# A change to a kernel

A Trainium2 kernel in raw Bass. Each change is traced through the code before it is run; then its result is given, and at the end why.

## The inputs

From the reference program:

~~~python
kernel_name = 'mk_flamingo_gated_d2_seqx_r8_1c8099'
~~~

The reference program's inputs, by name, type and shape:

~~~text
x: float32 [8, 128, 128]
ctx_1024: float32 [8, 128, 128]
mask_BxS2_bf0: bool [8, 128]
g_xattn: float32 [2]
g_ffn: float32 [2]
L0_xattn_Wq: float32 [128, 1024]
L0_xattn_Wk: float32 [128, 1024]
L0_xattn_Wv: float32 [128, 1024]
L0_xattn_Wo: float32 [1024, 128]
L0_xattn_bo: float32 [128]
L0_ffn_gate_w: float32 [12, 128]
L0_ffn_expert_bias: float32 [12]
L0_ffn_w1: float32 [8, 256, 128]
L0_ffn_w2: float32 [8, 128, 256]
L1_xattn_Wq: float32 [128, 128]
L1_xattn_bq: float32 [128]
L1_xattn_Wk: float32 [128, 128]
L1_xattn_bk: float32 [128]
L1_xattn_Wv: float32 [128, 128]
L1_xattn_bv: float32 [128]
L1_xattn_Wo: float32 [128, 128]
L1_xattn_bo: float32 [128]
L1_ffn_router_w: float32 [128, 8]
L1_ffn_router_b: float32 [8]
L1_ffn_routed_w1: float32 [8, 128, 64]
L1_ffn_routed_w3: float32 [8, 128, 64]
L1_ffn_routed_w2: float32 [8, 64, 128]
L1_ffn_shared_w1: float32 [2, 128, 64]
L1_ffn_shared_w3: float32 [2, 128, 64]
L1_ffn_shared_w2: float32 [2, 64, 128]
~~~

## The kernel

This version passes the check below. Parts that the changes do not touch are left out, as marked.

~~~python
import math
from contextlib import ExitStack
import numpy as np
import concourse.bass as bass
from concourse import mybir
F32 = mybir.dt.float32
F32R = mybir.dt.float32r
BF16 = mybir.dt.bfloat16
U8 = mybir.dt.uint8
ALU = mybir.AluOpType
ACT = mybir.ActivationFunctionType
X = mybir.AxisListType.X
P = 128
B = 8
T = B * P
HALF = T // 2
HB = B // 2
H4 = 4
G = 4
DH0 = 64
SCALE0 = DH0 ** -0.5
DH1 = 8
SCALE1 = DH1 ** -0.5
E0, E0F = 12, 8
E1, E1S = 8, 10
F1 = 64
C1 = E1S * F1 // P
STEPS = 2 * G
UNITS = 2 * STEPS
N0 = 2 * E0F
N1 = 2 * C1
MASKED = -float(2 ** 100)
EPS = 1e-5
def pair1(n):
    return (n % C1 - 1) % C1
def ring_order():
    uses = [("k", 0, 0), ("k", 0, 1), ("t", 0, 0), ("v", 0, 0), ("q", 0, 0), ("q", 0, 1), ("v", 0, 1)]
    for u in range(UNITS):
        s = u // 2 + 1
        if s < STEPS:
            uses += ([("k", s, 0), ("q", s, 0), ("k", s, 1)] if u % 2 == 0 else
                     [("q", s, 1), ("v", s, 0), ("v", s, 1)])
        uses += {4: [("t", 0, 1)], 12: [("t", 1, 0)], 13: [("l", 0, 0)], 14: [("k1", 0), ("k1", 1)],
                 15: [("v1", 0), ("v1", 1)]}.get(u, [])
        uses += {8: [("y0", 0, 0)], 9: [("y0", 0, 1)]}.get(u, [])
    for n in range(N0):
        uses += {0: [("y0", 1, 0)], 1: [("y0", 1, 1)], 5: [("t", 1, 1)], 6: [("l", 0, 1)], 10: [("t", 2, 0)],
                 11: [("q1", 0)]}.get(n, [])
    for b in range(B + 1):
        if b < B:
            uses.append(("m", b))
        uses += {0: [("t", 2, 1)], 1: [("q1", 1)], 5: [("y1", 0, 0), ("y1", 0, 1)], 7: [("t", 3, 0)],
                 B: [("l", 1, 0)]}.get(b, [])
        if b:
            uses.append(("o", b - 1))
    uses += [("y1", 1, 0), ("y1", 1, 1), ("g", 0), ("t", 3, 1)]
    for n in range(1, N1):
        if pair1(n) < C1 - 1:
            uses.append(("b", n))
        uses += {2: [("l", 1, 1)], 4: [("g", 1)]}.get(n, [])
    return uses
RING = ring_order()
USE = {name: k for k, name in enumerate(RING)}
AREAS = [("s", 0, 0), ("s", 0, 1)]
for seq in range(B):
    AREAS += [("s", seq + 1, 0), ("s", seq + 1, 1)] if seq + 1 < B else []
    AREAS += [("t", seq, 0), ("t", seq, 1)]
AREA = {name: k for k, name in enumerate(AREAS)}
def build(nc, x, ctxT, mask, g_x, g_f, w0, wo0, bo0, gw0, gb0, f0w1, f0w2,
          wqk1, bqk1, wv1, bv1, wo1, bo1, gw1, gb1, f1w13, f1w2,
          ident, causal, k_rows, zeros, col_sel, pairs, rev0, rev1, out):
    with ExitStack() as ctx:
        def sb(name, shape, dt=F32):
            return ctx.enter_context(nc.sbuf_tensor(name, shape, dt))
        def sem(name):
            return ctx.enter_context(nc.semaphore(name))
# ... lines 77 to 90 left out
        maskb = sb("maskb", [P, B, P], BF16)
        warm_sb = sb("warm_sb", [P, 512], BF16)
        row_of = sb("row_of", [P, 2, 32])
        tanh_g = sb("tanh_g", [P, 4])
# ... lines 95 to 110 left out
        q1s = arena_r[:, 0:4 * T].rearrange("p (i t) -> p i t", i=4)
# ... lines 112 to 119 left out
        PT = sb("PT", [P, 2, H4, P])
# ... lines 121 to 123 left out
        R = sb("R", [P, 2 * P])
# ... lines 125 to 133 left out
        q1_hi = sb("q1_hi", [P, HALF], F32R)
        q1_lo = sb("q1_lo", [P, HALF], F32R)
        v1f = sb("v1f", [P, B, P])
        NM = sb("NM", [P, P])
# ... lines 138 to 153 left out
        f1_hi, f1_lo = f1_r[:, 0], f1_r[:, 1]
        k1_hi, k1_lo = f1_r[:, 0, 0:T], f1_r[:, 1, 0:T]
        f1_w2 = sb("f1_w2", [P, C1, P])
        hid = sb("hid", [P, 2, 2, HALF])
        row_dram = nc.dram_tensor("row_dram", (2, P, T), F32, kind="Internal").ap()
        k_dram = nc.dram_tensor("k_dram", (16, 24, T), F32, kind="Internal").ap()
        q_dram = nc.dram_tensor("q_dram", (2, 16, 24, HALF), F32, kind="Internal").ap()
        SP, TP, OC, MB = (ctx.enter_context(nc.psum_tensor(n, [P, 2, 512], F32)) for n in ("SP", "TP", "OC", "MB"))
        SLOT = [SP, TP, OC]
        def half(h):
            return slice(HALF * h, HALF * (h + 1))
        def seqs(h):
            return slice(HB * h, HB * (h + 1))
        def batch(b):
            return slice(P * b, P * (b + 1))
        def by_seq(ap):
            return ap.rearrange("p (b k) -> p b k", b=HB)
        def nth(n, h):
            return 2 * n + h + 1
        def area(*name):
            return AREA[name] % 3, AREA[name] // 3
        in_x = [sem("in_x0"), sem("in_x1")]
        in_ctx = [sem("in_ctx0"), sem("in_ctx1")]
        in_id, in_mask, in_misc, in_r0, in_f0, in_f0w2, in_wo, in_w1, in_wv1, in_r1, in_f1, in_f1w2 = (
            sem(n) for n in ("in_id", "in_mask", "in_misc", "in_r0", "in_f0", "in_f0w2", "in_wo", "in_w1", "in_wv1",
                             "in_r1", "in_f1", "in_f1w2"))
        in_rows = sem("in_rows")
        in_w0 = [sem("in_w0a"), sem("in_w0b")]
        consts, ctx_hi, ctx_lo, mask_done, tanh_done, bog_done, bqk_done = (
            sem(n) for n in ("consts", "ctx_hi", "ctx_lo", "mask_done", "tanh_done", "bog_done", "bqk_done"))
        w_first = sem("w_first")
        w_hi, w_lo, f0_his, f0_los, f1_his, f1_los, w1_his, w1_los = (
            sem(n) for n in ("w_hi", "w_lo", "f0_his", "f0_los", "f1_his", "f1_los", "w1_his", "w1_los"))
        full = [sem("full0"), sem("full1")]
        logit_in = sem("logit_in")
        q_ready, k_ready, v_ready = sem("q_ready"), sem("k_ready"), sem("v_ready")
        scores, masked, maxed, shifted, turned, expd, o_full, o_sum, o_done = (
            sem(n) for n in ("scores", "masked", "maxed", "shifted", "turned", "expd", "o_full", "o_sum", "o_done"))
        stat, rstds, normed_, hi_, lo_, flat_, biased, res = (
            sem(n) for n in ("stat", "rstd", "xn", "xhi", "xlo", "xflat", "biased", "res"))
        diff, ediff, gated = ([sem(f"{n}{i}") for i in range(2)] for n in ("diff", "ediff", "gated"))
        h_full, hid_done, y_full, added = (sem(n) for n in ("h_full", "hid_done", "y_full", "added"))
        k1_his, k1_los, v1_done, v1_clear, v1_pad, k_moved = (
            sem(n) for n in ("k1_his", "k1_los", "v1_done", "v1_clear", "v1_pad", "k_moved"))
        warm_set = sem("warm_set")
        row_made, row_sent, row_moved = sem("row_made"), sem("row_sent"), sem("row_moved")
        k_sent, q_sent = sem("k_sent"), [sem("q_sent0"), sem("q_sent1")]
        q1_his, q1_los = sem("q1_his"), sem("q1_los")
        q_moved = [sem("q_moved0"), sem("q_moved1")]
        slot_full = [sem(f"slot_full{i}") for i in range(3)]
        maxed1, shifted1, expd1, o_sum1, o_done1 = (
            sem(n) for n in ("maxed1", "shifted1", "expd1", "o_sum1", "o_done1"))
        gate_hi, gate_lo, pairs_done, in_pairs = sem("gate_hi"), sem("gate_lo"), sem("pairs_done"), sem("in_pairs")
        h1_full, silu1, up1, y1_full = (sem(n) for n in ("h1_full", "silu1", "up1", "y1_full"))
        fin, stored = sem("fin"), sem("stored")
        order = {e: [sem(f"{e}_order"), 0] for e in ("dve", "pool")}
        def link(eng, name, ins):
            c = order[name]
            c[1] += 1
            ins.then_inc(c[0], 1)
            eng.wait_ge(c[0], c[1])
        def ring(name):
            return MB[:, USE[name] % 2, :]
        def wait_full(eng, name):
            eng.wait_ge(full[USE[name] % 2], USE[name] // 2 + 1)
        def ring_read(kind, a, b=0):
            return {"k": (k_ready, 2 * a + b + 1), "q": (q_ready, 2 * a + b + 1), "v": (v_ready, 2 * a + b + 1),
                    "t": (flat_, nth(a // 2, b)) if a % 2 else (lo_, nth(a, b)), "l": (logit_in, nth(a, b)),
                    "y0": (res, 2 * a + b + 1), "y1": (res, 4 + 2 * a + b + 1),
                    "k1": (k1_los, a + 1), "v1": (v1_done, a + 1), "q1": (q1_los, a + 1),
                    "m": (shifted1, a + 1), "o": (o_done1, a + 1), "g": (gate_lo, a + 1),
                    "b": (up1, 2 * a + 2)}[kind]
        def area_read(kind, b, j):
            return (maxed1 if kind == "s" else expd1), 2 * b + j + 1
        block = ctx.enter_context(nc.Block())
        @block.sync
        def _(sp):
            def spread(dst, src, n, s):
                sp.dma_start(dst, src.rearrange("(a t) -> a t", a=1).to_broadcast([P, n])).then_inc(s, 16)
            xt = x.rearrange("b t d -> t b d")
            sp.dma_start(x_sb[:, seqs(0), :], xt[:, seqs(0), :]).then_inc(in_x[0], 16)
# ... lines 235 to 238 left out
            sp.dma_start(x_sb[:, seqs(1), :], xt[:, seqs(1), :]).then_inc(in_x[1], 16)
            sp.dma_start(ctx_f[:, half(1)], ctxT[:, half(1)]).then_inc(in_ctx[1], 16)
            sp.dma_start(w0_raw[:, 1], w0[1]).then_inc(in_w0[1], 16)
            sp.dma_start(k_rows_sb[:], k_rows).then_inc(in_rows, 16)
# ... lines 243 to 245 left out
            spread(bo_sb[:, 1], bo1, P, in_misc)
            for g in range(2, G):
                sp.wait_ge(*((w_first, 2) if g == 2 else (w_lo, 2)))
                sp.dma_start(w0_raw[:, g % 2], w0[g]).then_inc(in_w0[g % 2], 16)
            sp.dma_start(wo_sb[:], wo0.rearrange("c p n -> p c n")).then_inc(in_wo, 16)
            sp.dma_start(gw_sb[0][:], gw0).then_inc(in_r0, 16)
            spread(gb_sb[0][:], gb0, E0, in_r0)
            spread(rev_sb[0][:], rev0, E0, in_r0)
            sp.dma_start(ew_raw[:].rearrange("p (e n) -> p e n", e=E0F), f0w1.rearrange("e p n -> p e n")
                         ).then_inc(in_f0, 16)
            sp.dma_start(f0_w2[:].rearrange("p e c n -> p e (c n)"), f0w2.rearrange("e p n -> p e n")
                         ).then_inc(in_f0w2, 16)
            sp.dma_start(w1_raw[:], wqk1).then_inc(in_w1, 16)
            sp.dma_start(bqk_raw[:], bqk1).then_inc(in_w1, 16)
            sp.dma_start(wv1_sb[:], wv1).then_inc(in_wv1, 16)
            spread(bv1_sb[:], bv1, P, in_wv1)
            sp.dma_start(wo1_sb[:], wo1).then_inc(in_wv1, 16)
            spread(col_sel_sb[:].rearrange("p i n -> p (i n)"), col_sel, 4 * P, in_wv1)
            sp.dma_start(gw_sb[1][:], gw1).then_inc(in_r1, 16)
            spread(gb_sb[1][:], gb1, E1, in_r1)
            spread(rev_sb[1][:], rev1, E1, in_r1)
            def split_heads(dram, hi, lo, parts, sent):
                for c in range(3):
                    sp.dma_start(dram[:, DH1 * c:DH1 * (c + 1), :], (hi, lo)[parts[c]].bitcast(F32)).then_inc(sent, 16)
                sp.wait_ge(sent, 48)
            def place_heads(dst, dram, tok, moved):
                for j in range(4):
                    sp.dma_start(dst[32 * j:32 * j + 24, :, tok].bitcast(F32),
                                 dram.rearrange("(j i) r t -> j r i t", j=4)[j]).then_inc(moved, 16)
            sp.wait_ge(row_made, 2)
            for n in range(2):
                sp.dma_start(row_dram[n], f1_r[:, n, 0:T].bitcast(F32)).then_inc(row_sent, 16)
            sp.wait_ge(row_sent, 32)
            wait_full(sp, ("v", STEPS - 1, 1))
            for n, dst in enumerate((k1s, q1s)):
                for j in range(4):
                    sp.dma_start(dst[32 * j + 24:32 * j + 32].bitcast(F32),
                                 row_dram[n].rearrange("(j i r) t -> j r i t", j=4, i=4)[j]).then_inc(row_moved, 16)
            sp.wait_ge(scores, UNITS)
            spread(v1pad.rearrange("p b i n -> p (b i n)"), zeros, 4 * T, v1_clear)
            sp.wait_ge(k1_los, 2)
            split_heads(k_dram, k1_hi, k1_lo, (0, 1, 0), k_sent)
            place_heads(k1s, k_dram, slice(0, T), k_moved)
            sp.wait_ge(f0_los, 4)
            sp.dma_start(ew_raw[:, 0:2 * P * C1].rearrange("p (e n) -> p e n", e=C1), f1w13.rearrange("e p n -> p e n")
                         ).then_inc(in_f1, 16)
            sp.wait_ge(v1_done, 2)
            sp.dma_start(pair_raw, pairs).then_inc(in_pairs, 16)
            sp.dma_start(f1_w2[:], f1w2.rearrange("e p n -> p e n")).then_inc(in_f1w2, 16)
            for h in range(2):
                sp.wait_ge(q1_los, h + 1)
                split_heads(q_dram[h], q1_hi[:], q1_lo[:], (0, 0, 1), q_sent[h])
                place_heads(q1s, q_dram[h], half(h), q_moved[h])
            ot = out.rearrange("b t d -> t b d")
            for k in range(4):
                sp.wait_ge(fin, k + 1)
                sp.dma_start(ot[:, 2 * k:2 * k + 2, :], xn[:, 2 * k:2 * k + 2, :]).then_inc(stored, 16)
            sp.wait_ge(stored, 64)
        @block.gpsimd
        def _(pool):
            g = nc.gpsimd
            def const(dst, value):
                g.memset(dst, value).then_inc(consts, 1)
            def rstd_of(n, h):
                pool.wait_ge(stat, nth(n, h))
                if n == h == 0:
                    pool.wait_ge(consts, 1)
                link(pool, "pool", g.tensor_scalar(var_eps[:, seqs(h)], mv[:, seqs(h), 1], EPS, None, ALU.add))
                g.tensor_tensor(rstd[:, seqs(h)], var_eps[:, seqs(h)], neg_half[:, seqs(h)], ALU.pow
                                ).then_inc(rstds, 1)
            def split_w0(gr, part):
                sl = slice(0, 512) if part == 0 else slice(512, 768)
                pool.wait_ge(w_hi, 2 * gr + part + 1)
                g.tensor_tensor(w0_lo[:, gr, sl], w0_raw[:, gr % 2, sl], w0_hi[:, gr, sl].bitcast(F32), ALU.subtract
                                ).then_inc(w_lo, 1)
            def split_f0(piece):
                sl = slice(512 * piece, 512 * (piece + 1))
                pool.wait_ge(f0_his, piece + 1)
                g.tensor_tensor(f0_lo[:, sl], ew_raw[:, sl], f0_hi[:, sl].bitcast(F32), ALU.subtract
                                ).then_inc(f0_los, 1)
            def split_f1(piece):
                sl = slice(320 * piece, 320 * (piece + 1))
                pool.wait_ge(f1_his, piece + 1)
                g.tensor_tensor(f1_lo[:, sl], ew_raw[:, sl], f1_hi[:, sl].bitcast(F32), ALU.subtract
                                ).then_inc(f1_los, 1)
            def add_bias(n, h):
                pool.wait_ge(normed_, HB * nth(n, h))
                pool.wait_ge(bog_done, 2)
                g.tensor_tensor(x_sb[:, seqs(h), :], x_sb[:, seqs(h), :],
                                bog[:, n // 2].unsqueeze(1).to_broadcast([P, HB, P]), ALU.add).then_inc(biased, 1)
            def shift(u, b):
                pool.wait_ge(maxed, 2 * u + b + 1)
                g.tensor_tensor(S_sb[:, b], S_sb[:, b], nmax[:, b].unsqueeze(2).to_broadcast([P, H4, P]), ALU.add
                                ).then_inc(shifted, 1)
            def best_difference(n, h):
                pool.wait_ge(diff[n], h + 1)
                g.tensor_tensor(rs[:, 3, :], euler[:], rs[:, 2, :], ALU.pow).then_inc(ediff[n], 1)
            g.memset(warm_sb[:], 0.0).then_inc(warm_set, 1)
            const(neg_half[:], -0.5)
            g.memset(k1_lo.bitcast(F32), 0.0).then_inc(row_made, 1)
            rstd_of(0, 0)
            const(euler[:], math.e)
# ... lines 348 to 378 left out
        def _(act):
            sc = nc.scalar
            def split_ctx(h):
                act.wait_ge(in_ctx[h], 16)
                sc.activation(ctxT_hi[:, half(h)], ctx_f[:, half(h)], ACT.Copy).then_inc(ctx_hi, 1)
            def split_w0(gr, part):
                sl = slice(0, 512) if part == 0 else slice(512, 768)
                act.wait_ge(in_w0[gr % 2], 16 * (gr // 2 + 1))
                sc.activation(w0_hi[:, gr, sl], w0_raw[:, gr % 2, sl], ACT.Copy).then_inc(w_hi, 1)
            def split_f0(piece):
                sl = slice(512 * piece, 512 * (piece + 1))
                act.wait_ge(in_f0, 16)
                sc.activation(f0_hi[:, sl], ew_raw[:, sl], ACT.Copy).then_inc(f0_his, 1)
            def split_f1(piece):
                sl = slice(320 * piece, 320 * (piece + 1))
                act.wait_ge(in_f1, 16)
                if piece == 0:
                    act.wait_ge(k_sent, 48)
                sc.activation(f1_hi[:, sl], ew_raw[:, sl], ACT.Copy).then_inc(f1_his, 1)
            def split_w1(j):
                sl = slice(P * j, P * (j + 1))
                act.wait_ge(in_w1, 32)
                sc.activation(w1_hi[:, sl], w1_raw[:, sl], ACT.Copy, scale=SCALE1 if j == 0 else 1.0
                              ).then_inc(w1_his, 1)
            def xnT_hi_copy(n, h):
                name = ("t", n, h)
                wait_full(act, name)
                sc.activation(xnT_hi[:, half(h)], ring(name), ACT.Copy).then_inc(hi_, 1)
            def queries0(s, p):
                name = ("q", s, p)
                wait_full(act, name)
                if s > 1:
                    act.wait_ge(scores, 2 * (s - 1))
                ins = sc.activation(qT[:, s % 2, p, :], ring(name), ACT.Copy, scale=SCALE0)
                ins.then_inc(q_ready, 1)
            def keys0(s, p):
                name = ("k", s, p)
                wait_full(act, name)
                if s > 1:
                    act.wait_ge(scores, 2 * (s - 1))
                ins = sc.activation(kT[:, s % 2, p, :], ring(name), ACT.Copy)
                ins.then_inc(k_ready, 1)
            def values0(s, w):
                name = ("v", s, w)
                wait_full(act, name)
                if s > 1:
                    act.wait_ge(o_full, 2 * (s - 1))
                ins = sc.activation(v0[:, s % 2, 2 * w:2 * w + 2, :], ring(name).rearrange("p (b n) -> p b n", b=2),
                                    ACT.Copy)
                ins.then_inc(v_ready, 1)
            def exp0(u, b):
                act.wait_ge(turned, 2 * u + b + 1)
                if u:
                    act.wait_ge(o_full, u)
                sc.activation(PT[:, b], TP[:, b, :].rearrange("p (h q) -> p h q", h=H4), ACT.Exp).then_inc(expd, 1)
            def keys1(h):
                name = ("k1", h)
                wait_full(act, name)
                act.wait_ge(bqk_done, 1)
                act.wait_ge(row_sent, 32)
                sc.activation(k1_hi[:, half(h)], ring(name), ACT.Identity, bias=bqk[:, 1:2]).then_inc(k1_his, 1)
            def key_rows():
                act.wait_ge(in_rows, 16)
                act.wait_ge(row_made, 1)
                sc.activation(k1_hi, k1_lo.bitcast(F32), ACT.Identity, bias=k_rows_sb[:, 0:1]).then_inc(row_made, 1)
            def queries1(h):
                name = ("q1", h)
                wait_full(act, name)
                if h:
                    act.wait_ge(q_sent[0], 48)
                sc.activation(q1_hi[:], ring(name), ACT.Identity, bias=bqk[:, 0:1]).then_inc(q1_his, 1)
            def values1(h, i):
                act.wait_ge(v1_done, h + 1)
                act.wait_ge(v1_clear, 16)
                heads = slice(HB * h, HB * (h + 1)), slice(None), slice(DH1 * i, DH1 * (i + 1))
                sc.activation(v1pad[:, :, i].rearrange("p b (j d) -> p b j d", j=4)[:, *heads],
                              v1f[:].rearrange("p b (j d) -> p b j d", j=4)[:, *heads], ACT.Copy).then_inc(v1_pad, 1)
            def silu0(n, c):
                act.wait_ge(h_full, 2 * n + c + 1)
                if n > 1:
                    act.wait_ge(y_full, n - 1)
                bank = (SP, TP)[n % 2]
                sc.activation(hid[:, n % 2, c, :], bank[:, c, :], ACT.Silu).then_inc(hid_done, 1)
# ... lines 462 to 471 left out
            def silu_1(n):
                act.wait_ge(h1_full, n + 1)
                if n > 1:
                    act.wait_ge(up1, 2 * (n - 1))
                bank = (OC, SP)[n % 2]
                sc.activation(hid[:, n % 2, 0, :], bank[:, 0, :], ACT.Silu).then_inc(silu1, 1)
            def gates_hi(h):
                name = ("g", h)
                wait_full(act, name)
                if h:
                    act.wait_ge(up1, 2 * C1)
                else:
                    act.wait_ge(q_sent[1], 48)
                sc.activation(gateT_hi, ring(name)[0:E1, :], ACT.Copy).then_inc(gate_hi, 1)
            def pair_rows():
                act.wait_ge(in_pairs, 16)
                sc.activation(pair_sel, pair_raw, ACT.Copy).then_inc(pairs_done, 1)
            act.dma_start(ctx_f[:, half(0)], ctxT[:, half(0)]).then_inc(in_ctx[0], 16)
            split_w0(0, 0)
            split_ctx(0)
# ... lines 492 to 546 left out
        def _(dve):
            v = nc.vector
            def statistics(n, h):
                if n == 0:
                    dve.wait_ge(in_x[h], 16)
                for b in range(HB * h, HB * (h + 1)):
                    ins = v.bn_stats(stats[:, b, :], x_sb[:, b, :])
                link(dve, "dve", ins)
                for b in range(HB * h, HB * (h + 1)):
                    ins = v.bn_aggr(mv[:, b, :], stats[:, b, :])
                ins.then_inc(stat, 1)
            def normed(n, h):
                dve.wait_ge(rstds, nth(n, h))
                dve.wait_ge(stat, nth(n, h))
                for b in range(HB * h, HB * (h + 1)):
                    v.scalar_tensor_tensor(xn[:, b, :], x_sb[:, b, :], mv[:, b, 0:1], rstd[:, b:b + 1].to_broadcast([P, P]),
                                           ALU.subtract, ALU.mult).then_inc(normed_, 1)
            def xnT_lo_copy(n, h):
                name = ("t", n, h)
                dve.wait_ge(hi_, nth(n, h))
                ins = v.tensor_tensor(xnT_lo[:, half(h)], ring(name), xnT_hi[:, half(h)].bitcast(F32), ALU.subtract)
                ins.then_inc(lo_, 1)
                if n % 2:
                    v.tensor_copy(xnT[:], ring(name)).then_inc(flat_, 1)
            def split_ctx(h):
                dve.wait_ge(ctx_hi, h + 1)
                v.tensor_tensor(ctxT_lo[:, half(h)], ctx_f[:, half(h)], ctxT_hi[:, half(h)].bitcast(F32), ALU.subtract
                                ).then_inc(ctx_lo, 1)
            def split_w0(part):
                sl = slice(0, 512) if part == 0 else slice(512, 768)
                dve.wait_ge(w_hi, part + 1)
                v.tensor_tensor(w0_lo[:, 0, sl], w0_raw[:, 0, sl], w0_hi[:, 0, sl].bitcast(F32), ALU.subtract
                                ).then_inc(w_first, 1)
            def make_mask(h):
                dve.wait_ge(in_mask, 32)
                v.scalar_tensor_tensor(maskb[:, seqs(h), :], by_seq(mask_u8[:, half(h)]), MASKED,
                                       causal_sb[:].unsqueeze(1).to_broadcast([P, HB, P]), ALU.mult, ALU.min
                                       ).then_inc(mask_done, 1)
            def output_bias():
                dve.wait_ge(tanh_done, 1)
                for n in range(2):
                    v.tensor_scalar(bog[:, n], bo_sb[:, n], tanh_g[:, n:n + 1], None, ALU.mult).then_inc(bog_done, 1)
# ... lines 589 to 598 left out
            def tile_max(u, b):
                dve.wait_ge(masked, 2 * u + b + 1)
                if u:
                    dve.wait_ge(shifted, 2 * (u - 1) + b + 1)
                v.tensor_reduce(nmax[:, b], S_sb[:, b], X, ALU.max, negate=True).then_inc(maxed, 1)
            def normalise(u):
                g, w = u // 2 % G, u % 2
# ... lines 606 to 620 left out
            def residual(n, h, w):
                name = ("y0" if n == 0 else "y1", h, w)
                b = HB * h + 2 * w
                wait_full(dve, name)
                dve.wait_ge(biased, nth(n, h))
                ins = v.scalar_tensor_tensor(x_sb[:, b:b + 2, :], ring(name)[:, 0:2 * P].rearrange("p (b d) -> p b d", b=2),
                                             tanh_g[:, n:n + 1], x_sb[:, b:b + 2, :], ALU.mult, ALU.add)
                ins.then_inc(res, 1)
            def stats_after(n, h):
                dve.wait_ge(res, 2 * nth(n // 2, h))
                statistics(n, h)
            def route_best(n, h, parts=(0, 1)):
# ... lines 633 to 636 left out
                L = logit[:, :, 0:ne]
                def first_best(src, best, onehot):
                    link(dve, "dve", v.tensor_reduce(rs[:, best, :], src, X, ALU.max))
                    link(dve, "dve", v.tensor_tensor(t_(2), src, wide(rs[:, best, :]), ALU.is_equal))
                    link(dve, "dve", v.tensor_tensor(t_(2), t_(2), over(rev_sb[n]), ALU.mult))
                    link(dve, "dve", v.tensor_reduce(rs[:, 7, :], t_(2), X, ALU.max))
                    link(dve, "dve", v.tensor_tensor(t_(onehot), t_(2), wide(rs[:, 7, :]), ALU.is_equal))
# ... lines 644 to 656 left out
            def route_gates(n, h):
# ... lines 658 to 669 left out
                if n == 1 and h == 1:
                    wait_full(dve, ("g", 0))
                v.tensor_tensor(dst, t_(4), t_(5), ALU.add).then_inc(gated[n], 1)
                if n == 0:
                    dve.wait_ge(gated[0], h + 1)
# ... lines 675 to 679 left out
            def expert0(n):
                h, e = n // E0F, n % E0F
                dve.wait_ge(y_full, n + 1)
                if n:
                    dve.wait_ge(added, n)
                for t in range(HB):
                    b = HB * h + t
                    ins = v.scalar_tensor_tensor(x_sb[:, b, :], OC[:, n % 2, batch(t)], gate0[:, b, e:e + 1], x_sb[:, b, :],
                                                 ALU.mult, ALU.add)
                ins.then_inc(added, 1)
            def stats_of_sum(h):
                dve.wait_ge(added, E0F * (h + 1))
                statistics(2, h)
            def bias_qk():
                dve.wait_ge(in_w1, 32)
                v.tensor_scalar(bqk[:, 0:1], bqk_raw[:, 0:1], SCALE1, None, ALU.mult)
                v.tensor_copy(bqk[:, 1:2], bqk_raw[:, 1:2]).then_inc(bqk_done, 1)
            def split_w1(j):
                sl = slice(P * j, P * (j + 1))
                dve.wait_ge(w1_his, j + 1)
                v.scalar_tensor_tensor(w1_lo[:, sl], w1_raw[:, sl], SCALE1 if j == 0 else 1.0, w1_hi[:, sl].bitcast(F32),
                                       ALU.mult, ALU.subtract).then_inc(w1_los, 1)
            def keys1(h):
                name = ("k1", h)
                dve.wait_ge(k1_his, h + 1)
                ins = v.scalar_tensor_tensor(k1_lo[:, half(h)], ring(name), bqk[:, 1:2], k1_hi[:, half(h)].bitcast(F32),
                                             ALU.add, ALU.subtract)
                ins.then_inc(k1_los, 1)
            def queries1(h):
                name = ("q1", h)
                dve.wait_ge(q1_his, h + 1)
                ins = v.scalar_tensor_tensor(q1_lo[:], ring(name), bqk[:, 0:1], q1_hi[:].bitcast(F32),
                                             ALU.add, ALU.subtract)
                ins.then_inc(q1_los, 1)
            def values1(h):
                name = ("v1", h)
                wait_full(dve, name)
                dve.wait_ge(in_wv1, 64)
                ins = v.tensor_tensor(v1f[:, seqs(h), :], by_seq(ring(name)),
                                      bv1_sb[:].unsqueeze(1).to_broadcast([P, HB, P]), ALU.add)
                ins.then_inc(v1_done, 1)
            def max1(b, j):
                slot, k = area("s", b, j)
                dve.wait_ge(slot_full[slot], k + 1)
                ins = v.tensor_reduce(NM[:].rearrange("p (j r) -> p j r", r=32)[:, 2 * j:2 * j + 2, 24:28],
                                      SLOT[slot][:].rearrange("p j (i k) -> p j i k", i=4), X, ALU.max, negate=True)
                ins.then_inc(maxed1, 1)
            def shift1(b):
                name = ("m", b)
                wait_full(dve, name)
                if b % HB == 0:
                    dve.wait_ge(q_moved[b // HB], 64)
                v.tensor_tensor(q1s[:, :, batch(b)], q1s[:, :, batch(b)].bitcast(F32),
                                ring(name)[:, 0:P].unsqueeze(1).to_broadcast([P, 4, P]), ALU.add).then_inc(shifted1, 1)
            def normalise1(b):
                name = ("o", b)
                wait_full(dve, name)
                if b:
                    dve.wait_ge(o_done1, b)
                v.reciprocal(R1[:], ring(name)[:, P:2 * P]).then_inc(o_sum1, 1)
                dve.wait_ge(o_sum1, b + 1)
                ins = v.tensor_tensor(oT1[:, batch(b)], ring(name)[:, 0:P], R1[:], ALU.mult)
                ins.then_inc(o_done1, 1)
            def hidden1(n):
                h, c = n // C1, pair1(n)
                dve.wait_ge(silu1, n + 1)
                if n > 1:
                    dve.wait_ge(y1_full, n - 1)
                bank = (OC, SP)[n % 2]
                ins = v.tensor_tensor(hid[:, n % 2, 1, :], hid[:, n % 2, 0, :], bank[:, 1, :], ALU.mult)
                if c == C1 - 1:
                    ins.then_inc(up1, 2)
                else:
                    ins.then_inc(up1, 1)
                    wait_full(dve, ("b", n))
                    dve.wait_ge(up1, 2 * n + 1)
                    v.tensor_tensor(hid[:, n % 2, 1, :], hid[:, n % 2, 1, :], ring(("b", n)), ALU.mult).then_inc(up1, 1)
            def gates_lo(h):
                dve.wait_ge(gate_hi, h + 1)
                v.tensor_tensor(gateT_lo, ring(("g", h))[0:E1, :], gateT_hi.bitcast(F32), ALU.subtract
                                ).then_inc(gate_lo, 1)
            def finish(h, w):
                b = HB * h + 2 * w
                dve.wait_ge(y1_full, C1 * (h + 1))
                v.scalar_tensor_tensor(xn[:, b:b + 2, :], TP[:, h, 2 * P * w:2 * P * (w + 1)].rearrange("p (b d) -> p b d", b=2),
                                       tanh_g[:, 3:4], x_sb[:, b:b + 2, :], ALU.mult, ALU.add).then_inc(fin, 1)
# ... lines 766 to 771 left out
            make_mask(0)
            hooks = {1: [lambda: split_ctx(1)], 2: [lambda: statistics(0, 1), output_bias], 3: [lambda: normed(0, 1)],
                     4: [lambda: xnT_lo_copy(0, 1)], 5: [lambda: make_mask(1)],
                     10: [lambda: stats_after(1, 0), bias_qk],
# ... lines 776 to 791 left out
            hooks = {0: [lambda: residual(0, 1, 0)], 1: [lambda: residual(0, 1, 1), lambda: stats_after(1, 1)],
                     3: [lambda: normed(1, 1)], 4: [lambda: xnT_lo_copy(1, 1)],
                     5: [lambda: route_best(0, 1, (0,))], 6: [lambda: route_best(0, 1, (1,))],
                     7: [lambda: stats_of_sum(0), lambda: route_gates(0, 1)], 8: [lambda: normed(2, 0)],
                     9: [lambda: xnT_lo_copy(2, 0)], 10: [lambda: queries1(0)]}
            for n in range(N0):
                expert0(n)
                for hook in hooks.get(n, ()):
                    hook()
            stats_of_sum(1)
# ... lines 802 to 804 left out
            normed(2, 1)
            early = {1: [lambda: queries1(1)], 7: [lambda: xnT_lo_copy(3, 0)]}
            mid = {0: [lambda: xnT_lo_copy(2, 1)], 5: [lambda: residual(1, 0, 0), lambda: residual(1, 0, 1)]}
            late = {5: [lambda: stats_after(3, 0)], 6: [lambda: normed(3, 0)]}
# ... lines 809 to 823 left out
            residual(1, 1, 0)
            residual(1, 1, 1)
            stats_after(3, 1)
            route_gates(1, 0)
            hooks = {0: [lambda: normed(3, 1), lambda: gates_lo(0)], 1: [lambda: xnT_lo_copy(3, 1)],
                     2: [lambda: route_best(1, 1)], 3: [lambda: route_gates(1, 1)], 4: [lambda: gates_lo(1)],
                     5: [lambda: finish(0, 0), lambda: finish(0, 1)]}
            for n in range(N1):
                hidden1(n)
                for hook in hooks.get(n, ()):
                    hook()
            finish(1, 0)
            finish(1, 1)
        @block.tensor
        def _(pe):
            mm = nc.tensor.matmul
            taken = [0]
            def take(name):
                k = USE[name]
                assert taken[0] == k, (name, k, taken[0])
                taken[0] += 1
                if k > 1:
                    pe.wait_ge(*ring_read(*RING[k - 2]))
                return MB[:, k % 2, :]
            def done(name, ins):
                ins.then_inc(full[USE[name] % 2], 1)
            def three(out_, w, m, start=True, stop=True):
                mm(out_, w[0], m[0], start=True, stop=False)
                mm(out_, w[0], m[1], start=False, stop=False)
                return mm(out_, w[1], m[0], start=False, stop=True)
            def keep_clock(dst, times):
                for _ in range(times):
                    mm(dst, warm_sb[:, 0:P], warm_sb[:, 0:dst.shape[-1]], start=True, stop=True)
            def xn_transposes(n, h):
                name = ("t", n, h)
                bank = take(name)
                pe.wait_ge(normed_, HB * nth(n, h))
                if n == h == 0:
                    pe.wait_ge(in_id, 16)
                for b in range(HB):
                    ins = nc.tensor.transpose(bank[:, batch(b)], xn[:, HB * h + b, :], id_sb[:])
                done(name, ins)
            def weights0(s, part):
                if s == 0:
                    pe.wait_ge(w_first, part + 1)
                elif s < G:
                    pe.wait_ge(w_lo, 2 * s + part - 1)
            def keys0(s, p):
                h, g = s // G, s % G
                name = ("k", s, p)
                bank = take(name)
                weights0(s, 0)
                if g == 0:
                    pe.wait_ge(ctx_lo, h + 1)
                c = slice(256 + P * p, 256 + P * (p + 1))
                done(name, three(bank, (w0_hi[:, g, c], w0_lo[:, g, c]), (ctxT_hi[:, half(h)], ctxT_lo[:, half(h)])))
            def queries0(s, p):
                h, g = s // G, s % G
                name = ("q", s, p)
                bank = take(name)
                if g == 0:
                    pe.wait_ge(lo_, nth(0, h))
                c = slice(P * p, P * (p + 1))
                done(name, three(bank, (w0_hi[:, g, c], w0_lo[:, g, c]), (xnT_hi[:, half(h)], xnT_lo[:, half(h)])))
            def values0(s, w):
                h, g = s // G, s % G
                name = ("v", s, w)
                bank = take(name)
                weights0(s, 1)
                for b in range(2):
                    o = batch(HB * h + 2 * w + b)
                    ins = three(bank[:, 256 * b:256 * (b + 1)], (ctxT_hi[:, o], ctxT_lo[:, o]),
                                (w0_hi[:, g, 512:768], w0_lo[:, g, 512:768]))
                done(name, ins)
            def scores0(u):
                s, w = u // 2, u % 2
# ... lines 900 to 903 left out
                for b in range(2):
                    o = batch(2 * w + b)
                    for p in range(2):
                        for r in range(2):
                            rows = slice(DH0 * r, DH0 * (r + 1))
                            ins = mm(SP[:, r, P * (2 * b + p):P * (2 * b + p + 1)], qT[rows, s % 2, p, o],
                                     kT[rows, s % 2, p, o], start=True, stop=True)
                ins.then_inc(scores, 1)
            def turn0(u, b):
                pe.wait_ge(shifted, 2 * u + b + 1)
                if u:
                    pe.wait_ge(expd, 2 * (u - 1) + b + 1)
                for i in range(H4):
                    ins = nc.tensor.transpose(TP[:, b, P * i:P * (i + 1)], S_sb[:, b, i, :], id_sb[:])
                ins.then_inc(turned, 1)
# ... lines 919 to 937 left out
            def output0(h, w):
                name = ("y0", h, w)
                bank = take(name)
                pe.wait_ge(o_done, 8 * h + 7 + w)
                pe.wait_ge(in_wo, 16)
                for b in range(2):
                    for k in range(8):
                        ins = mm(bank[:, batch(b)], oT[:, k, batch(2 * w + b)], wo_sb[:, k, :], start=(k == 0), stop=(k == 7))
                done(name, ins)
            def logits(n, h):
                name = ("l", n, h)
                bank = take(name)
                ne = E0 if n == 0 else E1
                pe.wait_ge(flat_, nth(n, h))
                pe.wait_ge((in_r0, in_r1)[n], 48)
                for b in range(HB):
                    ins = mm(bank[:, ne * b:ne * (b + 1)], xnT[:, batch(b)], gw_sb[n][:], start=True, stop=True)
                done(name, ins)
            def hidden0(n):
                h, e = n // E0F, n % E0F
                if n == 0:
                    pe.wait_ge(f0_los, 4)
                    pe.wait_ge(masked, 2 * UNITS)
                    pe.wait_ge(lo_, nth(1, 0))
                elif n == 1:
                    pe.wait_ge(expd, 2 * UNITS)
                else:
                    pe.wait_ge(hid_done, 2 * (n - 1))
                if n == E0F:
                    pe.wait_ge(lo_, nth(1, 1))
                for c in range(2):
                    o = slice(2 * P * e + P * c, 2 * P * e + P * (c + 1))
                    three((SP, TP)[n % 2][:, c, :], (f0_hi[:, o], f0_lo[:, o]), (xnT_hi[:, half(h)], xnT_lo[:, half(h)])
                          ).then_inc(h_full, 1)
            def expert0(n):
                e = n % E0F
                pe.wait_ge(hid_done, 2 * (n + 1))
                if n == 0:
                    pe.wait_ge(in_f0w2, 16)
                    pe.wait_ge(o_done, UNITS)
                elif n > 1:
                    pe.wait_ge(added, n - 1)
                for t in range(HB):
                    for c in range(2):
                        ins = mm(OC[:, n % 2, batch(t)], hid[:, n % 2, c, batch(t)], f0_w2[:, e, c, :],
                                 start=(c == 0), stop=(c == 1))
                ins.then_inc(y_full, 1)
            def keys1(h):
                name = ("k1", h)
                bank = take(name)
                pe.wait_ge(w1_los, 2)
                done(name, three(bank, (w1_hi[:, P:2 * P], w1_lo[:, P:2 * P]), (ctxT_hi[:, half(h)], ctxT_lo[:, half(h)])))
            def values1(h):
                name = ("v1", h)
                bank = take(name)
                pe.wait_ge(in_wv1, 64)
                for b in range(HB):
                    ins = mm(bank[:, batch(b)], ctx_f[:, batch(HB * h + b)], wv1_sb[:], start=True, stop=True)
                done(name, ins)
            def queries1(h):
                name = ("q1", h)
                bank = take(name)
                pe.wait_ge(lo_, nth(2, h))
                done(name, three(bank, (w1_hi[:, 0:P], w1_lo[:, 0:P]), (xnT_hi[:, half(h)], xnT_lo[:, half(h)])))
            def slot_for(kind, b, j):
                slot, k = area(kind, b, j)
                if k:
                    pe.wait_ge(*area_read(*AREAS[AREA[kind, b, j] - 3]))
                elif slot == 2:
                    pe.wait_ge(added, N0)
                else:
                    pe.wait_ge(hid_done, 2 * N0)
                return slot
            def scores1(b, j):
                slot = slot_for("s", b, j)
                pe.wait_ge(k_moved, 64)
                pe.wait_ge(q_moved[b // HB], 64)
                if b == 0:
                    pe.wait_ge(row_moved, 128)
                for i in range(4):
                    for r in range(2):
                        rows = slice(32 * (2 * j + r), 32 * (2 * j + r + 1))
                        ins = mm(SLOT[slot][:, r, batch(i)], q1s[rows, i, batch(b)], k1s[rows, i, batch(b)],
                                 start=True, stop=True)
                ins.then_inc(slot_full[slot], 1)
            def turned1(b, j):
                slot = slot_for("t", b, j)
                pe.wait_ge(shifted1, b + 1)
                for i in range(4):
                    for r in range(2):
                        rows = slice(32 * (2 * j + r), 32 * (2 * j + r + 1))
                        ins = mm(SLOT[slot][:, r, batch(i)], k1s[rows, i, batch(b)], q1s[rows, i, batch(b)],
                                 start=True, stop=True)
                ins.then_inc(slot_full[slot], 1)
            def maxima1(b):
                name = ("m", b)
                bank = take(name)
                if b == 0:
                    keep_clock(bank[:, 256:512], 24)
                pe.wait_ge(maxed1, 2 * (b + 1))
                done(name, nc.tensor.transpose(bank[:, 0:P], NM[:], id_sb[:]))
            def outputs1(b):
                bank = take(("o", b))
                pe.wait_ge(expd1, 2 * (b + 1))
                pe.wait_ge(v1_pad, 4 * (b // HB + 1))
                for i in range(4):
                    for j in range(4):
                        rows = slice(32 * j, 32 * (j + 1))
                        mm(bank[rows, 0:P], v1pad[:, b, i, rows], PT1[:, b % 2, j, i, :], start=(i == 0), stop=(i == 3))
                for i in range(4):
                    for j in range(4):
                        rows = slice(32 * j, 32 * (j + 1))
                        ins = mm(bank[rows, P:2 * P], col_sel_sb[:, i, rows], PT1[:, b % 2, j, i, :],
                                 start=(i == 0), stop=(i == 3))
                done(("o", b), ins)
            def output1(h, w):
                name = ("y1", h, w)
                bank = take(name)
                pe.wait_ge(o_done1, HB * h + 2 * w + 2)
                for b in range(2):
                    ins = mm(bank[:, batch(b)], oT1[:, batch(HB * h + 2 * w + b)], wo1_sb[:], start=True, stop=True)
                done(name, ins)
            def hidden1(n):
                h, c = n // C1, pair1(n)
                if n == 0:
                    pe.wait_ge(f1_los, 4)
                    pe.wait_ge(lo_, nth(3, 0))
                    pe.wait_ge(*area_read("t", B - 2, 1))
                elif n == 1:
                    pe.wait_ge(*area_read("t", B - 1, 0))
                elif n > 1:
                    pe.wait_ge(up1, 2 * (n - 1))
                    if n == C1:
                        pe.wait_ge(lo_, nth(3, 1))
                for k in range(2):
                    o = slice(2 * P * c + P * k, 2 * P * c + P * (k + 1))
                    ins = three((OC, SP)[n % 2][:, k, :], (f1_hi[:, o], f1_lo[:, o]), (xnT_hi[:, half(h)], xnT_lo[:, half(h)]))
                ins.then_inc(h1_full, 1)
# ... lines 1076 to 1095 left out
            def spread_gates(n):
                name = ("b", n)
                bank = take(name)
                pe.wait_ge(pairs_done, 1)
                pe.wait_ge(gate_lo, n // C1 + 1)
                c = pair1(n)
                mm(bank, pair_sel[:, c, :], gateT_hi, start=True, stop=False)
                done(name, mm(bank, pair_sel[:, c, :], gateT_lo, start=False, stop=True))
            pe.wait_ge(warm_set, 1)
            keep_clock(SP[:, 0, :], 20)
            keys0(0, 0)
            keys0(0, 1)
            xn_transposes(0, 0)
            values0(0, 0)
            queries0(0, 0)
            queries0(0, 1)
            values0(0, 1)
            hooks = {4: [lambda: xn_transposes(0, 1)], 12: [lambda: xn_transposes(1, 0)], 13: [lambda: logits(0, 0)],
                     14: [lambda: keys1(0), lambda: keys1(1)], 15: [lambda: values1(0), lambda: values1(1)]}
            pe.wait_ge(consts, 6)
            for u in range(UNITS + 1):
# ... lines 1117 to 1119 left out
                if s < STEPS:
                    if u % 2 == 0:
                        keys0(s, 0)
                    else:
                        queries0(s, 1)
                if u:
                    outputs0(u - 1)
                if s < STEPS:
                    if u % 2 == 0:
                        queries0(s, 0)
                    else:
                        values0(s, 0)
                    turn0(u, 0)
                    if u % 2 == 0:
                        keys0(s, 1)
                    else:
                        values0(s, 1)
                for hook in hooks.get(u, ()):
                    hook()
                if u < UNITS:
                    if s >= STEPS:
                        turn0(u, 0)
                    turn0(u, 1)
                if u in (8, 9):
                    output0(0, u - 8)
                if u == UNITS - 1:
                    hidden0(0)
            hooks = {0: [lambda: output0(1, 0)], 1: [lambda: output0(1, 1)], 5: [lambda: xn_transposes(1, 1)],
                     6: [lambda: logits(0, 1)], 10: [lambda: xn_transposes(2, 0)], 11: [lambda: queries1(0)]}
            for n in range(N0):
                for hook in hooks.get(n, ()):
                    hook()
                if n + 1 < N0:
                    hidden0(n + 1)
                expert0(n)
            hooks = {0: [lambda: xn_transposes(2, 1)], 1: [lambda: queries1(1)],
                     5: [lambda: output1(0, 0), lambda: output1(0, 1)], 7: [lambda: xn_transposes(3, 0)]}
            scores1(0, 0)
            scores1(0, 1)
            scores1(1, 0)
            for b in range(B):
                maxima1(b)
                if b + 1 < B:
                    if b:
                        scores1(b + 1, 0)
                    scores1(b + 1, 1)
                for hook in hooks.get(b, ()):
                    hook()
                if b:
                    outputs1(b - 1)
                turned1(b, 0)
                turned1(b, 1)
            logits(1, 0)
            hidden1(0)
            outputs1(B - 1)
            hidden1(1)
            output1(1, 0)
            output1(1, 1)
            gates_turn(0)
            expert1(0)
            xn_transposes(3, 1)
            for n in range(1, N1):
                if pair1(n) < C1 - 1:
                    spread_gates(n)
                if n == 2:
                    logits(1, 1)
                if n + 1 < N1:
                    hidden1(n + 1)
                if n == 4:
                    gates_turn(1)
                expert1(n)
def kernel(**inp):
    import numpy as np
    import concourse.bacc as bacc
# ... lines 1194 to 1202 left out
    k_rows = (row % 8 == row // 8 % 4).astype(np.float32)[:, None]
    col_sel = (row[None, :] // DH1 % 4 == np.arange(4)[:, None]).astype(np.float32).reshape(4 * P)
    pairs = (row[None, None, :] // F1 + 2 * np.arange(C1 - 1)[None, :, None] == np.arange(E1)[:, None, None]).astype(np.float32)
    arrays = {
# ... lines 1207 to 1225 left out
    args = {k: nc.dram_tensor(f"in_{k}", v.shape, mybir.dt.from_np(v.dtype), kind="ExternalInput").ap()
            for k, v in arrays.items()}
    out = nc.dram_tensor("out_x", (B, P, P), F32, kind="ExternalOutput").ap()
# ... lines 1229 to 1232 left out
~~~

## The check

Each version is built for the chip and then run in the instruction-level simulator with its race detector on. The run must end, and the outputs must be finite and agree with the reference within bounds. A version can fail by a data race, a semaphore race, a deadlock, NaN or inf, wrong values, a read of memory that it has not written, or a refusal by the build. The simulator fills memory that was never written with NaN and refuses most reads of bytes that still belong to an earlier tile.

## Change 1, to the kernel above

~~~diff
--- before.py
+++ after.py
@@ -49,7 +49,7 @@
     for b in range(B + 1):
         if b < B:
             uses.append(("m", b))
-        uses += {0: [("t", 2, 1)], 1: [("q1", 1)], 5: [("y1", 0, 0), ("y1", 0, 1)], 7: [("t", 3, 0)],
+        uses += {0: [("t", 2, 1), ("w", 0), ("q1", 1)], 5: [("y1", 0, 0), ("y1", 0, 1)], 7: [("t", 3, 0)],
                  B: [("l", 1, 0)]}.get(b, [])
         if b:
             uses.append(("o", b - 1))
@@ -199,7 +199,7 @@
         row_made, row_sent, row_moved = sem("row_made"), sem("row_sent"), sem("row_moved")
         k_sent, q_sent = sem("k_sent"), [sem("q_sent0"), sem("q_sent1")]
         q1_his, q1_los = sem("q1_his"), sem("q1_los")
-        q_moved = [sem("q_moved0"), sem("q_moved1")]
+        q_moved = [sem(f"q_moved{i}") for i in range(4)]
         slot_full = [sem(f"slot_full{i}") for i in range(3)]
         maxed1, shifted1, expd1, o_sum1, o_done1 = (
             sem(n) for n in ("maxed1", "shifted1", "expd1", "o_sum1", "o_done1"))
@@ -264,10 +264,8 @@
             sp.dma_start(gw_sb[1][:], gw1).then_inc(in_r1, 16)
             spread(gb_sb[1][:], gb1, E1, in_r1)
             spread(rev_sb[1][:], rev1, E1, in_r1)
-            def split_heads(dram, hi, lo, parts, sent):
-                for c in range(3):
-                    sp.dma_start(dram[:, DH1 * c:DH1 * (c + 1), :], (hi, lo)[parts[c]].bitcast(F32)).then_inc(sent, 16)
-                sp.wait_ge(sent, 48)
+            def send_heads(dram, c, src, sent):
+                sp.dma_start(dram[:, DH1 * c:DH1 * (c + 1), :], src.bitcast(F32)).then_inc(sent, 16)
             def place_heads(dst, dram, tok, moved):
                 for j in range(4):
                     sp.dma_start(dst[32 * j:32 * j + 24, :, tok].bitcast(F32),
@@ -284,7 +282,9 @@
             sp.wait_ge(scores, UNITS)
             spread(v1pad.rearrange("p b i n -> p (b i n)"), zeros, 4 * T, v1_clear)
             sp.wait_ge(k1_los, 2)
-            split_heads(k_dram, k1_hi, k1_lo, (0, 1, 0), k_sent)
+            for c, src in enumerate((k1_hi, k1_lo, k1_hi)):
+                send_heads(k_dram, c, src, k_sent)
+            sp.wait_ge(k_sent, 48)
             place_heads(k1s, k_dram, slice(0, T), k_moved)
             sp.wait_ge(f0_los, 4)
             sp.dma_start(ew_raw[:, 0:2 * P * C1].rearrange("p (e n) -> p e n", e=C1), f1w13.rearrange("e p n -> p e n")
@@ -293,9 +293,15 @@
             sp.dma_start(pair_raw, pairs).then_inc(in_pairs, 16)
             sp.dma_start(f1_w2[:], f1w2.rearrange("e p n -> p e n")).then_inc(in_f1w2, 16)
             for h in range(2):
+                sp.wait_ge(q1_his, h + 1)
+                send_heads(q_dram[h], 0, q1_hi[:], q_sent[h])
+                send_heads(q_dram[h], 1, q1_hi[:], q_sent[h])
                 sp.wait_ge(q1_los, h + 1)
-                split_heads(q_dram[h], q1_hi[:], q1_lo[:], (0, 0, 1), q_sent[h])
-                place_heads(q1s, q_dram[h], half(h), q_moved[h])
+                send_heads(q_dram[h], 2, q1_lo[:], q_sent[h])
+                sp.wait_ge(q_sent[h], 48)
+                for w in range(2):
+                    tok = slice(2 * P * w, 2 * P * (w + 1))
+                    place_heads(q1s[:, :, half(h)][:, :, tok], q_dram[h][:, :, tok], slice(0, 2 * P), q_moved[2 * h + w])
             ot = out.rearrange("b t d -> t b d")
             for k in range(4):
                 sp.wait_ge(fin, k + 1)
@@ -727,8 +733,8 @@
             def shift1(b):
                 name = ("m", b)
                 wait_full(dve, name)
-                if b % HB == 0:
-                    dve.wait_ge(q_moved[b // HB], 64)
+                if b % 2 == 0:
+                    dve.wait_ge(q_moved[b // 2], 64)
                 v.tensor_tensor(q1s[:, :, batch(b)], q1s[:, :, batch(b)].bitcast(F32),
                                 ring(name)[:, 0:P].unsqueeze(1).to_broadcast([P, 4, P]), ALU.add).then_inc(shifted1, 1)
             def normalise1(b):
@@ -842,7 +848,7 @@
                 k = USE[name]
                 assert taken[0] == k, (name, k, taken[0])
                 taken[0] += 1
-                if k > 1:
+                if k > 1 and RING[k - 2][0] != "w":
                     pe.wait_ge(*ring_read(*RING[k - 2]))
                 return MB[:, k % 2, :]
             def done(name, ins):
@@ -853,7 +859,11 @@
                 return mm(out_, w[1], m[0], start=False, stop=True)
             def keep_clock(dst, times):
                 for _ in range(times):
-                    mm(dst, warm_sb[:, 0:P], warm_sb[:, 0:dst.shape[-1]], start=True, stop=True)
+                    ins = mm(dst, warm_sb[:, 0:P], warm_sb[:, 0:dst.shape[-1]], start=True, stop=True)
+                return ins
+            def fill_wait(b):
+                name = ("w", b)
+                done(name, keep_clock(take(name)[:, 0:256], 16))
             def xn_transposes(n, h):
                 name = ("t", n, h)
                 bank = take(name)
@@ -1011,7 +1021,7 @@
             def scores1(b, j):
                 slot = slot_for("s", b, j)
                 pe.wait_ge(k_moved, 64)
-                pe.wait_ge(q_moved[b // HB], 64)
+                pe.wait_ge(q_moved[b // 2], 64)
                 if b == 0:
                     pe.wait_ge(row_moved, 128)
                 for i in range(4):
@@ -1152,7 +1162,7 @@
                 if n + 1 < N0:
                     hidden0(n + 1)
                 expert0(n)
-            hooks = {0: [lambda: xn_transposes(2, 1)], 1: [lambda: queries1(1)],
+            hooks = {0: [lambda: xn_transposes(2, 1)],
                      5: [lambda: output1(0, 0), lambda: output1(0, 1)], 7: [lambda: xn_transposes(3, 0)]}
             scores1(0, 0)
             scores1(0, 1)
@@ -1165,10 +1175,14 @@
                     scores1(b + 1, 1)
                 for hook in hooks.get(b, ()):
                     hook()
+                turned1(b, 0)
                 if b:
                     outputs1(b - 1)
-                turned1(b, 0)
+                else:
+                    fill_wait(b)
                 turned1(b, 1)
+                if b == 0:
+                    queries1(1)
             logits(1, 0)
             hidden1(0)
             outputs1(B - 1)
~~~

### Trace

1. The hunks, in order:
- `ring_order`: ("w", 0) is added after ("t", 2, 1), and ("q1", 1) moves from b=1 to b=0. MB parities shift from o0 on.
- `q_moved` goes from two semaphores to four.
- `split_heads` becomes `send_heads`, without a wait inside.
- The key path sends three pieces, then waits `k_sent` 48.
- The query path: two hi sends after `q1_his`, the lo send after `q1_los`, then placement in two pieces of 256 tokens, on `q_moved[2*h+w]`.
- `shift1` waits `q_moved[b // 2]` when b is even.
- `take` skips its wait when RING[k-2] is a "w".
- `keep_clock` returns its last matmul; `fill_wait` is new and writes 256 columns of a ring bank.
- `scores1` waits `q_moved[b // 2]`.
- The PE hook for b=1 is dropped; `turned1(b, 0)` moves ahead of `outputs1(b-1)`, `fill_wait(0)` runs at b=0, and `queries1(1)` ends b=0.

2. Does PE take names in RING order? With m0 at offset 0 the list is m0 0, t(2,1) 1, w0 2, q1(1) 3, m1 4, o0 5, m2 6, o1 7, m3 8, o2 9, m4 10, o3 11, m5 12, y1(0,0) 13, y1(0,1) 14, o4 15, m6 16, o5 17, m7 18, t(3,0) 19, o6 20, l(1,0) 21, o7 22. PE at b=0: `maxima1(0)`, the hook `xn_transposes(2, 1)`, `fill_wait(0)`, `queries1(1)`: 0, 1, 2, 3. At b=1: m1, then o0. At b=5: m5, both y1, o4. At b=7: m7, t(3,0), o6. Then `logits(1, 0)` and `outputs1(7)`. The assert `taken[0] == k` holds throughout.

3. Which bank reuse is guarded? w0 (offset 2) waits the reader of m0, `(shifted1, 1)`. q1(1) waits t(2,1), `lo_` >= nth(2,1) = 6. m1 skips the wait because w0 has no reader. Its bank's last reader was m0's, already waited for by w0 on the same engine. o0 waits `q1_los` 2, m2 waits `shifted1` 2, o1 waits `o_done1` 1. From o0 on, each offset is the old one plus one, so from o1 on the k-2 pairs equal the old pairs. No bank is overwritten before its read, and DVE and PE do not meet in one bank: PE enters w0's bank only after `shifted1` 1, and the sole reader of m0 is `shift1(0)`.

4. Do the `full` counts stay right? `fill_wait` calls `done`, which increments `full[USE % 2]` once, and `wait_full` computes `USE[name] // 2 + 1` from the same table. All increments come from PE matmuls, and the Trainium skill's page on TensorE says MATMULs complete in program order. m1's wait value cannot be met by w0's increment, since that value is one higher.

5. Is the new filler matmul legal? Output is `take(name)[:, 0:256]`, fp32 PSUM, 1 KiB within one bank. The moving operand is `warm_sb[:, 0:256]` of a [P, 512] BF16 tensor that Pool set before `warm_set`, which PE waited for at its start. `start=True` overwrites. m1's transpose then rewrites columns 0:128, and `shift1` reads only `[:, 0:P]`. In-order PE writes close it.

6. Query sends. `q1_hi` is read by two DMAs after `q1_his` h+1 and `q1_lo` by a third after `q1_los` h+1. The overwrite by ACT's `queries1(1)` waits `q_sent[0]` 48, meaning all three DMAs are complete; DVE's write of `q1_lo` waits `q1_his` 2, which follows that. `q_dram[h]` is read after `sp.wait_ge(q_sent[h], 48)`. Only the full total of 48 is waited for, so partial counts from shared increments do no harm. For the keys, the same three pieces (hi, lo, hi) and the wait remain.

7. Placement shapes. `q1s[:, :, half(h)][:, :, tok]` is [128, 4, 256]; the target is `[32j:32j+24, :, 0:256]`, thus (24, 4, 256). The source `q_dram[h][:, :, tok]` is (16, 24, 256), rearranged and indexed to (24, 4, 256). Partitions come from dim 0 only. Each semaphore gets 4 × 16 = 64. Index check: b=0,1 → 0 (tokens 0:256), b=2,3 → 1 (256:512), b=4,5 → 2 (512:768), b=6,7 → 3. That matches `2 * h + w`. The duplicated piece order was (0, 0, 1), and is now hi, hi, lo.

8. Can the second piece overwrite something in use? It lands in sequences 2 and 3 of `q1s` while `scores1(0)`, `scores1(1)` and `shift1(0)` touch sequences 0 and 1: disjoint columns. `scores1(2, ·)` waits `q_moved[1]`. `shift1(2)` waits it also, and `shift1(3)` follows on DVE. The rows 24:32 are covered by `row_moved` 128 at b=0 as before.

9. Does `turned1(b, 0)` before `outputs1(b-1)` deadlock? It waits `shifted1` b+1 and, through `slot_for`, area i-3. For b=1, t(1,0) is area 8, slot 2, and waits t(0,1), `expd1` 2; b=2 gives area 12 waiting t(1,1), `expd1` 4. `outputs1(b-1)` waits `expd1` 2b anyway. The new demand is that DVE's `shift1(b)` does not stand behind `normalise1(b-1)`. The DVE loop is in the omitted lines 809 to 823. In the passing version, though, o0 sat two places after m1 and `take` waited `shifted1` 2 before it, so `shift1(1)` cannot be behind `normalise1(0)`; likewise o6 waited for m7. A uniform loop body extends this to every b.

10. PT1 reuse: `outputs1(b-1)` reads `PT1[:, (b-1) % 2]`, while exp of t(b,0) writes the other buffer, last read by `outputs1(b-2)`. That was issued in trip b-1, before `turned1(b, 0)`, so even an exp guarded only by `slot_full` is ordered by PE completion order. `exp1` itself is left out.

11. Does the earlier `queries1(1)` close a cycle? PE now waits `lo_` 6 before m1 and `scores1(2, ·)`. DVE does `xnT_lo_copy(2, 1)` in `mid` at b=0, with t(2,1) already issued. A cycle would need `max1(2, ·)` ahead of it in trip 0; that order is in omitted lines, but maxima of sequence 2 belong naturally to trip 1. PE also waits `q1_los` 2 before o0, hence before t(1,1). DVE's copy is `early` at b=1; the omitted lines may put it after, or, by the name `early`, apparently before `shift1(1)`. If so, ACT's `queries1(1)` already had to precede exp of sequence 1, since that exp needs `shifted1` 2. ACT's order is left out and cannot be confirmed. `q_sent[0]` depends on SP and the first query half alone.

12. Slot order s(0,0), s(0,1), s(1,0), s(1,1), t(0,0), t(0,1), s(2,0), ... is the PE order still. Two more semaphores stay below the 256 on the core, of which some are reserved.

13. Weighing: no printed line shows a fault. The riskiest new access is the filler write into m0's bank followed by m1 without a wait; `take(("w", 0))` waiting `(shifted1, 1)` closes it. What remains is a cycle through the unseen ACT and DVE loop order at `q1_los` 2 or `lo_` 6, which the hook tables make unlikely. The version is expected to pass.

Verdict before the run: it passes the check (chance of passing: 86 in 100).

### Result

The version passed the check. It also gave the right result on a Trainium2 chip.

## Why change 1 passed

A near version failed with a semaphore race:

~~~text
SemaphoreRace: PE (I-3318) waits for semaphore $183 q_moved0 >= 64, which can be met by SP (I-119) (incremented it to 16), SP (I-120) (incremented it to 32), SP (I-121) (incremented it to 48), SP (I-122) (incremented it to 64) and also by SP (I-123) (incremented it to 80), SP (I-124) (incremented it to 96), SP (I-125) (incremented it to 112), SP (I-126) (incremented it to 128): on hardware the wait may pass after either.
~~~

From that version to this one (the hunks that bear on the fault; 4 others are left out):

~~~diff
--- before.py
+++ after.py
@@ -200,5 +200,5 @@
         k_sent, q_sent = sem("k_sent"), [sem("q_sent0"), sem("q_sent1")]
         q1_his, q1_los = sem("q1_his"), sem("q1_los")
-        q_moved = [sem("q_moved0"), sem("q_moved1")]
+        q_moved = [sem(f"q_moved{i}") for i in range(4)]
         slot_full = [sem(f"slot_full{i}") for i in range(3)]
         maxed1, shifted1, expd1, o_sum1, o_done1 = (
@@ -302,5 +302,5 @@
                 for w in range(2):
                     tok = slice(2 * P * w, 2 * P * (w + 1))
-                    place_heads(q1s[:, :, half(h)][:, :, tok], q_dram[h][:, :, tok], slice(0, 2 * P), q_moved[h])
+                    place_heads(q1s[:, :, half(h)][:, :, tok], q_dram[h][:, :, tok], slice(0, 2 * P), q_moved[2 * h + w])
             ot = out.rearrange("b t d -> t b d")
             for k in range(4):
@@ -735,5 +735,5 @@
                 wait_full(dve, name)
                 if b % 2 == 0:
-                    dve.wait_ge(q_moved[b // HB], 64 * (b % HB // 2 + 1))
+                    dve.wait_ge(q_moved[b // 2], 64)
                 v.tensor_tensor(q1s[:, :, batch(b)], q1s[:, :, batch(b)].bitcast(F32),
                                 ring(name)[:, 0:P].unsqueeze(1).to_broadcast([P, 4, P]), ALU.add).then_inc(shifted1, 1)
@@ -1018,5 +1022,5 @@
                 slot = slot_for("s", b, j)
                 pe.wait_ge(k_moved, 64)
-                pe.wait_ge(q_moved[b // HB], 64 * (b % HB // 2 + 1))
+                pe.wait_ge(q_moved[b // 2], 64)
                 if b == 0:
                     pe.wait_ge(row_moved, 128)
~~~

Placement of each half of the queries is now two groups of four DMAs, issued on SP with no wait between them. That is where the change could most easily break. `place_heads(..., q_moved[2 * h + w])` keeps it right: each semaphore receives only 4 × 16 = 64. `wait_ge(q_moved[b // 2], 64)` in `scores1`, and the same wait in `shift1` for even b, therefore needs every DMA of its own 256-token piece and nothing else.

The near version put both groups on `q_moved[h]`, which rose to 128, and waited for 64 or 128. Its message says so: the PE wait for `q_moved0 >= 64` can be met by I-119 to I-122 and also by I-123 to I-126. The former are likely the w=0 group of h=0 and the latter its w=1 group; the message does not name the pieces.

The message shows the fault, and the Trainium skill's page on DMA gives the ground: engines finish independently, so increments of a later DMA in flight can fill the count of an earlier one when the wait asks for less than the full total; the page advises one semaphore per in-flight slot. Before the change one group of four fed each `q_moved[h]`, so 64 was the full total.

The filler is sound too: `take(("w", 0))` waits for `shifted1` 1, and m1 follows on PE.

The trace in hindsight. The forecast was right. Step 7 decided it: "Each semaphore gets 4 × 16 = 64", with b=0,1 to 0 through b=6,7 to 3. It did not ask what a shared semaphore would have allowed, and step 13 named the filler write as the riskiest access instead. Step 9's extension to every b, step 10 on `exp1`, and step 11's "apparently before `shift1(1)`" and its remarks on ACT's order rested on left-out lines. The pass settles that those orders neither deadlock nor race in the simulator; the chip run separately shows a right result there.

To carry over. When one group of DMAs is cut into pieces that are awaited separately, check that pieces in flight together have their own semaphores and that any increment beyond the awaited value is ordered after the wait or after the increments the wait counts; without such an order, a threshold of 64 on a semaphore that reaches 128 does not identify the first piece.
